# A change to a kernel

A Trainium2 kernel in raw Bass. Each change is traced through the code before it is run; then its result is given, and at the end why.

## The inputs

From the reference program:

~~~python
kernel_name = 'mk_seq_postln_d1_jaxref_r8_1cb8d7'
~~~

The reference program's inputs, by name, type and shape:

~~~text
L0_attn_hidden_states: float32 [4, 256, 256]
L0_attn_ln_w: float32 [256]
L0_attn_ln_b: float32 [256]
L0_attn_W_in: float32 [256, 1288]
L0_attn_dt_bias: float32 [8]
L0_attn_A_log: float32 [8]
L0_attn_D: float32 [8]
L0_attn_norm_w: float32 [512]
L0_attn_W_out: float32 [512, 256]
L0_attn_fc1_w: float32 [256, 1024]
L0_attn_fc1_b: float32 [1024]
L0_attn_fc2_w: float32 [1024, 256]
L0_attn_fc2_b: float32 [256]
L0_ffn_w_fc: float32 [640, 256]
L0_ffn_w_proj: float32 [256, 640]
~~~

## The kernel

This version passes the check below. Parts that the changes do not touch are left out, as marked.

~~~python
import concourse.bass as bass
from concourse import mybir
from contextlib import ExitStack
P = 128
D = 256
KD = D // P
T = 1024
NT = T // P
SEQS = 4
SL = T // SEQS
HALF = T // 2
TPH = HALF // P
NH = 8
HD = 64
GROUPS = 2
REP = NH // GROUPS
DI = NH * HD
KI = DI // P
F1 = 1024
KF = F1 // P
H2 = 640
KH = H2 // P
HP = (KH + 1) // 2
XD = GROUPS * HD + NH
WX = XD + GROUPS * HD
EPS = 1e-5
RING = 6
FSLOTS = 3
PAIRS = REP
# ... lines 30 to 68 stand in the diff
        elif kind != "SCAN":
            alloc.append(step)
            filled.append(step)
    return alloc, filled
def block_kernel(nc: bass.Bass, x, w_xdb, w_c, w_z, fc1, fc2, w_out, q_fc, q_proj, cols, rows, b2, out):
# ... lines 74 to 77 left out
    alloc, filled = psum_plan()
    BANK = {n: i % RING for i, n in enumerate(alloc)}
    USE = {n: i // RING for i, n in enumerate(alloc)}
    DONE = {n: i + 1 for i, n in enumerate(filled)}
    f_uses = [("T", 0, 0), ("T", 0, 1)] + [("FC1", 0, m) for m in range(KF)] + [("T", 1, 0), ("T", 1, 1)]
    f_uses += [("FC1", 1, m) for m in range(KF)] + [("FF1", s, m) for s in range(SEQS) for m in range(HP)]
    FUSE = {n: i for i, n in enumerate(f_uses)}
    hi_uses = []
    for h in range(2):
        hi_uses += [("BT", h)] + [("C", h, i) for i in range(PAIRS)] + [("CUMT", h)]
# ... lines 88 to 94 stand in the diff
        def sem(name):
            return ctx.enter_context(nc.semaphore(name))
# ... lines 97 to 106 stand in the diff
        xdt = sb("xdt", [P, 2, DI])
        yb = sb("yb", [P, PAIRS, SL])
        with (nc.sbuf_tensor("wx_hi", [P, KD, WX], f32r) as wx_hi, nc.sbuf_tensor("wx_lo", [P, KD, WX], f32r) as wx_lo,
              nc.sbuf_tensor("wc_hi", [P, KD, DI], f32r) as wc_hi, nc.sbuf_tensor("wc_lo", [P, KD, DI], f32r) as wc_lo,
              nc.sbuf_tensor("wz_hi", [P, KD, DI], f32r) as wz_hi, nc.sbuf_tensor("wz_lo", [P, KD, DI], f32r) as wz_lo):
# ... lines 112 to 117 stand in the diff
        ftmp = sb("ftmp", [P, FSLOTS, HALF])
        f1_hi, f1_lo = sb("f1_hi", [P, KD, F1], f32r), sb("f1_lo", [P, KD, F1], f32r)
        f2_hi, f2_lo = sb("f2_hi", [P, KF, D], f32r), sb("f2_lo", [P, KF, D], f32r)
        wo_hi, wo_lo = sb("wo_hi", [P, KI, D], f32r), sb("wo_lo", [P, KI, D], f32r)
        q1, q2 = sb("q1", [P, KD, H2], f32r), sb("q2", [P, KH, D], f32r)
# ... lines 123 to 137 stand in the diff
        sel = sb("sel", [40, NH, P], f32r)
        cumt = sb("cumt", [40, HALF], f32r)
# ... lines 140 to 146 stand in the diff
        mhalf = sb("mhalf", [P, 2])
        rstd = sb("rstd", [P, NT])
        mse = sb("mse", [P, SEQS, 2])
# ... lines 150 to 155 left out
        LNW, LNB, FB1, NW, DV = 0, KD, 2 * KD, 2 * KD + KF, 2 * KD + KF + KI
        banks = [ctx.enter_context(nc.psum_tensor(f"bank{i}", [P, 512], f32)) for i in range(RING)]
        ybank = [ctx.enter_context(nc.psum_tensor(f"ybank{i}", [P, DI], f32)) for i in range(2)]
        x_in = [sem(f"x_in{s}") for s in range(SEQS)]
# ... lines 160 to 177 left out
        psum_filled = sem("psum_filled")
# ... lines 179 to 196 left out
        sqs_ready = sem("sqs_ready")
        b2_ready = sem("b2_ready")
# ... lines 199 to 202 left out
        def wait_filled(eng, *name):
            eng.wait_ge(psum_filled, DONE[name])
# ... lines 205 to 261 left out
        def _(pe):
            def take(*name):
                if USE[name] > 0:
                    pe.wait_ge(bank_read[BANK[name]], USE[name])
                return banks[BANK[name]]
            def product(dst, lhs, rhs, n, start=True):
                steps = [(a, c, k) for k in range(n) for a, c in ((0, 0), (0, 1), (1, 0))]
                for i, (a, c, k) in enumerate(steps):
                    last = nc.tensor.matmul(dst, lhs(k)[a], rhs(k)[c], start=start and i == 0,
                                            stop=i == len(steps) - 1)
                return last
            def feat(k, c0=0, n=HALF):
                return feat_hi[:, k, c0:c0 + n], feat_lo[:, k, c0:c0 + n]
            def transposes(name, src, t0):
                dst = take(*name)
                for j in range(2):
                    for k in range(KD):
                        last = nc.tensor.transpose(dst[:, k * SL + j * P:k * SL + (j + 1) * P],
                                                   src[:, t0 + j, k * P:(k + 1) * P], ident[:])
                last.then_inc(psum_filled, 1)
            def x_transposes(h, b):
# ... lines 283 to 289 stand in the diff
                    pe.wait_ge(w_hi, 1)
                    pe.wait_ge(w_lo, 1)
                dst = take("XD", h, b)
                for j in range(2):
                    last = product(dst[:, j * XD:(j + 1) * XD], lambda k, c=(2 * b + j) * P: feat(k, c, P),
                                   lambda k: (wx_hi[:, k, 0:XD], wx_lo[:, k, 0:XD]), KD)
                last.then_inc(psum_filled, 1)
            def feature_major(name, hi, lo, c):
                product(take(*name)[:], lambda k: (hi[:, k, c:c + P], lo[:, k, c:c + P]), feat,
                        KD).then_inc(psum_filled, 1)
# ... lines 300 to 314 left out
            def weight_means():
                pe.wait_ge(absum_ready, 2)
                nc.tensor.matmul(take("AM")[:, 0:2], tri1[:, 1, :], absum[:], start=True, stop=True)\
                    .then_inc(psum_filled, 1)
            def sums_by_token(h):
                pe.wait_ge(dt_ready, h + 1)
                tri, one, da = tri1[:, 0, :], tri1[:, 1, :], dtw[:, 7, :, :]
                dst = take("CUMS", h)
                for b in range(2):
                    c = 2 * b * NH
                    nc.tensor.matmul(dst[:, c:c + NH], tri, da[:, 2 * b, :], start=True, stop=True)
                    nc.tensor.matmul(dst[:, c + NH:c + 2 * NH], one, da[:, 2 * b, :], start=True, stop=False)
                    last = nc.tensor.matmul(dst[:, c + NH:c + 2 * NH], tri, da[:, 2 * b + 1, :],
                                            start=False, stop=True)
                last.then_inc(psum_filled, 1)
            def sums_by_head(h):
                da = dtw[:, 7, :, :]
                dst = take("CUMT", h)
                for b in range(2):
                    c = b * SL
                    nc.tensor.matmul(dst[0:NH, c:c + SL], da[:, 2 * b, :], tri1[:].rearrange("p a c -> p (a c)"),
                                     start=True, stop=False)
# ... lines 337 to 343 stand in the diff
                        pe.wait_ge(sel_ready, 1)
                c0 = (s % 2) * SL
                dst = take("CB", s, i)
                for a in range(2):
# ... lines 348 to 364 stand in the diff
                if i == 0:
                    pe.wait_ge(xdt_ready, s + 1)
                if i % 2 == 0 and s > 0:
                    pe.wait_ge(y_read, 2 * s + i // 2 - 1)
                for a in range(2):
                    e = decay[:, n % ESLOTS, a, :]
                    head = slice((a * REP + i) * HD, (a * REP + i + 1) * HD)
                    dst = ybank[i // 2][a * HD:(a + 1) * HD, (i % 2) * SL:(i % 2 + 1) * SL]
                    nc.tensor.matmul(dst, xdt[:, 0, head], e[:, 0:SL], start=True, stop=False)
                    last = nc.tensor.matmul(dst[:, P:SL], xdt[:, 1, head], e[:, SL:BLK], start=False, stop=True)
                last.then_inc(y_summed, 1)
            def mlp_down(s, j):
                if s == 0 and j == 0:
                    pe.wait_ge(w_hi, 7)
                    pe.wait_ge(w_lo_pool, 4)
                    pe.wait_ge(b2_ready, 3)
                if j == 0 and s % 2 == 0:
                    pe.wait_ge(f_split, FUSE[("FC1", s // 2, KF - 1)] + 1)
                c = ((s % 2) * 2 + j) * P
                dst = take("FW", s, j)[:, 0:D]
                nc.tensor.matmul(dst, ones_r[:], b2_hl[:], start=True, stop=False)
                product(dst, lambda k: (g_hi[:, k, c:c + P], g_lo[:, k, c:c + P]),
                        lambda k: (f2_hi[:, k, :], f2_lo[:, k, :]), KF, start=False)
            def out_projection(s, j):
# ... lines 389 to 393 left out
                product(bank("FW", s, j)[:, D:2 * D],
                        lambda k: (yt_hi[:, k, j * P:(j + 1) * P], yt_lo[:, k, j * P:(j + 1) * P]),
                        lambda k: (wo_hi[:, k, :], wo_lo[:, k, :]), KI).then_inc(psum_filled, 1)
            def square_sums(s):
                pe.wait_ge(sqs_ready, 2 * s + 2)
# ... lines 399 to 405 stand in the diff
                pe.wait_ge(x1_ready, s + 1)
                transposes(("X1T", s), xs, 2 * s)
            def ternary_up(s, m2):
                if m2 == 0:
                    wait_read(pe, "X1T", s)
                    if s == 0:
                        pe.wait_ge(q_ready, 2)
                dst = take("FF1", s, m2)
                c = (s % 2) * SL
                for m in range(2 * m2, min(2 * m2 + 2, KH)):
                    for n in range(2 * KD):
                        last = nc.tensor.matmul(dst[:, (m % 2) * SL:(m % 2 + 1) * SL], q1[:, n // 2, m * P:(m + 1) * P],
                                                feat(n // 2, c, SL)[n % 2], start=n == 0, stop=n == 2 * KD - 1)
                last.then_inc(psum_filled, 1)
            def ternary_down(s, j):
                if j == 0:
                    pe.wait_ge(f_split, FUSE[("FF1", s, HP - 1)] + 1)
                dst = take("FF2", s, j)
                for n in range(2 * KH):
                    h = (h_hi, h_lo)[n % 2]
                    last = nc.tensor.matmul(dst[:, 0:D], h[:, s % 2, n // 2, j * P:(j + 1) * P], q2[:, n // 2, :],
                                            start=n == 0, stop=n == 2 * KH - 1)
                last.then_inc(psum_filled, 1)
            stages = {
# ... lines 430 to 436 stand in the diff
            for step in tensor_order():
                stages[step[0]](*step[1:])
        @block.scalar
        def _(act):
            def weight_hi(u):
                act.wait_ge(w_in[u], 16)
                if u == 7:
                    for k in range(KI):
                        last = nc.scalar.activation(piece_hi[u][:, k, :], staged(u)[:, k, :], ACT.Copy,
                                                    scale=colv[:, NW + k:NW + k + 1])
                else:
                    last = nc.scalar.activation(piece_hi[u], staged(u), ACT.Copy)
                last.then_inc(w_hi, 1)
# ... lines 450 to 454 left out
            def features(h, b):
                wait_filled(act, "T", h, b)
                f = f_slot("T", h, b)
                src = bank("T", h, b)
                for k in range(KD):
                    last = nc.scalar.activation(f[:, k * SL:(k + 1) * SL], src[:, k * SL:(k + 1) * SL], ACT.Identity,
                                                scale=colv[:, LNW + k:LNW + k + 1], bias=colv[:, LNB + k:LNB + k + 1])
                last.then_inc(done_with("T", h, b), 1)
            def token_major_x(h, b):
                wait_filled(act, "XD", h, b)
                nc.scalar.activation(xd[:, 2 * b:2 * b + 2, :],
# ... lines 466 to 471 stand in the diff
                wait_filled(act, "BT", h)
                for g in range(GROUPS):
                    for half in range(2):
                        last = nc.scalar.activation(b_hh[half * HD:(half + 1) * HD, g, :],
                                                    bank("BT", h)[g * HD:(g + 1) * HD, :], ACT.Copy)
                last.then_inc(hi_taken, 1)
            def c_features(h, i):
                wait_filled(act, "C", h, i)
                for g in range(GROUPS):
                    last = nc.scalar.activation(c_hl[0:HD, g, i, :], bank("C", h, i)[g * HD:(g + 1) * HD, :], ACT.Copy)
                last.then_inc(hi_taken, 1)
            def step_exponentials(h):
                act.wait_ge(u_abs, h + 1)
                nc.scalar.activation(dtw[:, 2, :, :], dtw[:, 1, :, :], ACT.Exp, scale=-1.0).then_inc(u_exp, 1)
            def gates(h, i):
                wait_filled(act, "Z", h, i)
                nc.scalar.activation(zs[:, i, :], bank("Z", h, i)[:], ACT.Silu).then_inc(done_with("Z", h, i), 1)
            def gelu(h, m):
                wait_filled(act, "FC1", h, m)
                nc.scalar.activation(f_slot("FC1", h, m), bank("FC1", h, m)[:], ACT.Gelu_apprx_tanh,
                                     bias=colv[:, FB1 + m:FB1 + m + 1]).then_inc(done_with("FC1", h, m), 1)
            def sums_out(h):
                wait_filled(act, "CUMS", h)
                nc.scalar.activation(cums[:], bank("CUMS", h)[:, 0:TPH * NH].rearrange("p (t n) -> p t n", t=TPH),
                                     ACT.Copy).then_inc(done_with("CUMS", h), 1)
                wait_filled(act, "CUMT", h)
                nc.scalar.activation(cumt[0:NH, :], bank("CUMT", h)[0:NH, :], ACT.Copy).then_inc(hi_taken, 1)
            def decays(s, i):
# ... lines 500 to 503 left out
                if s % 2 == 0 and i == 0:
                    wait_read(act, "CUMS", s // 2)
                if n >= ESLOTS:
                    act.wait_ge(y_summed, n - ESLOTS + 1)
                wait_filled(act, "CB", s, i)
                src = bank("CB", s, i)
                for a in range(2):
                    head = a * REP + i
                    e = decay[:, n % ESLOTS, a, :]
                    nc.scalar.activation(e[:, 0:SL], src[:, a * SL:(a + 1) * SL], ACT.Exp, scale=-1.0,
                                         bias=cums[:, t0, head:head + 1])
                    last = nc.scalar.activation(e[:, SL:BLK], src[:, a * SL + P:(a + 1) * SL], ACT.Exp, scale=-1.0,
                                                bias=cums[:, t0 + 1, head:head + 1])
                last.then_inc(done_with("CB", s, i), 1)
# ... lines 518 to 524 stand in the diff
                wait_filled(act, "SS", s)
                nc.scalar.activation(mse[:, s, :], bank("SS", s)[:, 0:4:2], ACT.Copy, scale=1.0 / DI, bias=EPS)\
                    .then_inc(done_with("SS", s), 1)
            def x1_features(s):
                wait_filled(act, "X1T", s)
                c = (s % 2) * SL
                nc.scalar.activation(feat_hi[:, :, c:c + SL], bank("X1T", s)[:].rearrange("p (k t) -> p k t", k=KD),
                                     ACT.Copy).then_inc(hi_taken, 1)
            def squared_relus(s):
                for m2 in range(HP):
                    name = ("FF1", s, m2)
                    wait_filled(act, *name)
                    w = SL * min(2, KH - 2 * m2)
                    f = f_slot(*name)[:, 0:w]
                    nc.scalar.activation(f, bank(*name)[:, 0:w], ACT.Relu).then_inc(done_with(*name), 1)
                    wait_read(act, *name)
                    nc.scalar.activation(f, f, ACT.Square).then_inc(h_ready, 1)
            def weight_sums():
                act.wait_ge(q_in, 32)
                for n in range(2):
                    if n > 0:
                        act.wait_ge(absum_ready, n)
                    nc.scalar.activation(q_below[:], q_raw[:, n, :], ACT.Abs, accum_out=absum[:, n:n + 1])\
# ... lines 548 to 550 left out
            act.dma_start(b2_row[:], b2).then_inc(b2_in, 16)
            weight_hi(0)
            act.wait_ge(vec_in, 32)
            nc.scalar.activation(expa[:], rowv[:, NH:2 * NH], ACT.Exp).then_inc(expa_ready, 1)
            features(0, 0)
# ... lines 556 to 608 stand in the diff
        @block.vector
        def _(dve):
            steps = [0]
# ... lines 612 to 617 left out
            def statistics(tiles):
                marks = [mark(nc.vector.bn_stats(st[:, t, :], xs[:, t, :])) for t in tiles]
                for t, m in zip(tiles, marks):
# ... lines 621 to 623 left out
            def normalise(t, dst):
                return nc.vector.tensor_scalar(dst, xs[:, t, :], mv[:, t, 0:1], rstd[:, t:t + 1],
                                               ALU.subtract, ALU.mult)
            def first_norm_statistics(s):
                dve.wait_ge(x_in[s], 16)
                statistics((2 * s, 2 * s + 1))
            def first_norm(s):
                dve.wait_ge(rstd_ready, s + 1)
# ... lines 632 to 638 stand in the diff
                if u == 7:
                    for k in range(KI):
                        last = nc.vector.scalar_tensor_tensor(piece_lo[u][:, k, :], staged(u)[:, k, :],
# ... lines 642 to 652 left out
            def features(h, b):
                wait_read(dve, "T", h, b)
# ... lines 655 to 657 left out
            def step_inputs(h):
                for b in range(2):
                    wait_read(dve, "XD", h, b)
                if h == 0:
                    dve.wait_ge(vec_in, 32)
                link(nc.vector.tensor_tensor(dtw[:, 0, :, :], xd[:, :, XD - NH:XD],
                                             rowv[:, 0:NH].unsqueeze(1).broadcast_to([P, TPH, NH]), ALU.add))
                nc.vector.scalar_tensor_tensor(dtw[:, 1, :, :], dtw[:, 0, :, :], -1.0, dtw[:, 0, :, :], ALU.mult,
                                               ALU.max).then_inc(u_abs, 1)
# ... lines 667 to 683 left out
            def b_features(h):
                dve.wait_ge(hi_taken, HI[("BT", h)])
# ... lines 686 to 688 left out
                        last = nc.vector.tensor_tensor(b_ll[r, g, :], bank("BT", h)[g * HD:(g + 1) * HD, :],
                                                       b_hh[r, g, :].bitcast(f32), ALU.subtract)
                last.then_inc(done_with("BT", h), 1)
            def c_features(h, i):
                dve.wait_ge(hi_taken, HI[("C", h, i)])
                for g in range(GROUPS):
                    last = nc.vector.tensor_tensor(c_hl[HD:P, g, i, :], bank("C", h, i)[g * HD:(g + 1) * HD, :],
                                                   c_hl[0:HD, g, i, :].bitcast(f32), ALU.subtract)
                last.then_inc(done_with("C", h, i), 1)
            def ternary_means():
                wait_filled(dve, "AM")
                link(nc.vector.tensor_scalar(am[:], bank("AM")[:, 0:2], 1.0 / (D * H2), 1e-5, ALU.mult, ALU.max))
                nc.vector.tensor_tensor(am11[:], am[:, 0:1], am[:, 0:1], ALU.mult).then_inc(done_with("AM"), 1)
# ... lines 702 to 711 left out
            def gelu_parts(h, m):
                wait_read(dve, "FC1", h, m)
                split_f(("FC1", h, m), g_hi[:, m, :], g_lo[:, m, :], f_of("FC1", h, m))
            def sums_out(h):
                dve.wait_ge(hi_taken, HI[("CUMT", h)])
                nc.vector.tensor_tensor(cumt[32:32 + NH, :], bank("CUMT", h)[0:NH, :], cumt[0:NH, :].bitcast(f32),
                                        ALU.subtract).then_inc(done_with("CUMT", h), 1)
            def weighted_scores(s, i):
                n = s * PAIRS + i
                wait_read(dve, "CB", s, i)
                for a in range(2):
                    wait_filled(dve, "G", s, i, a)
                    e = decay[:, n % ESLOTS, a, :]
                    nc.vector.tensor_tensor(e, bank("G", s, i, a)[:, 0:BLK], e, ALU.mult)\
                        .then_inc(done_with("G", s, i, a), 1)
            def gated(s, k):
                tokens = slice((s % 2) * SL, (s % 2 + 1) * SL)
                pairs = slice(2 * k, 2 * k + 2)
                dve.wait_ge(y_summed, s * PAIRS + 2 * k + 2)
# ... lines 731 to 747 left out
            def joined(s):
# ... lines 749 to 755 left out
                for j in range(2):
                    t = 2 * s + j
                    dve.wait_ge(dve_step, marks[j])
                    nc.vector.scalar_tensor_tensor(xs[:, t, :], bank("FW", s, j)[:, D:2 * D], rsy[:, t:t + 1],
                                                   xs[:, t, :], ALU.mult, ALU.add).then_inc(done_with("FW", s, j), 1)
            def second_norm_statistics(s):
                for j in range(2):
                    wait_read(dve, "FW", s, j)
                statistics((2 * s, 2 * s + 1))
            def second_norm(s):
                dve.wait_ge(rstd_ready, NORMS.index(("second", s)) + 1)
                for j in range(2):
                    last = normalise(2 * s + j, xs[:, 2 * s + j, :])
                last.then_inc(x1_ready, 1)
            def x1_features(s):
                dve.wait_ge(hi_taken, HI[("X1T", s)])
                c = (s % 2) * SL
                nc.vector.tensor_tensor(feat_lo[:, :, c:c + SL], bank("X1T", s)[:].rearrange("p (k t) -> p k t", k=KD),
                                        feat_hi[:, :, c:c + SL].bitcast(f32), ALU.subtract)\
                    .then_inc(done_with("X1T", s), 1)
            def squared_parts(s):
                if s >= 2:
                    wait_filled(dve, "FF2", s - 2, 1)
                for m2 in range(HP):
                    dve.wait_ge(h_ready, s * HP + m2 + 1)
                    m = slice(2 * m2, min(2 * m2 + 2, KH))
                    w = SL * (m.stop - m.start)
                    split_f(("FF1", s, m2), h_hi[:, s % 2, m, :], h_lo[:, s % 2, m, :],
                            f_of("FF1", s, m2)[:, 0:w].rearrange("p (k t) -> p k t", t=SL))
            def output_sums(s):
# ... lines 786 to 796 left out
            def outputs(s):
                dve.wait_ge(rstd_ready, NORMS.index(("third", s)) + 1)
                for t in (2 * s, 2 * s + 1):
                    normalise(t, xs[:, t, :]).then_inc(out_ready, 1)
            first_norm_statistics(0)
            weight_lo(0)
# ... lines 803 to 806 left out
            weight_lo(1)
# ... lines 808 to 811 left out
            nc.vector.tensor_copy(ones_r[:], tri1[0:64, 1, :]).then_inc(b2_ready, 1)
            nc.vector.tensor_copy(b2_hl[0:1, :], b2_row[:]).then_inc(b2_ready, 1)
            dve.wait_ge(b2_ready, 2)
# ... lines 815 to 824 stand in the diff
                b_features(h)
                for i in range(PAIRS):
                    c_features(h, i)
                step_sizes(h)
                if h == 0:
                    first_norm_statistics(2)
# ... lines 831 to 876 stand in the diff
            outputs(2)
            squared_parts(3)
            output_sums(3)
            outputs(3)
        @block.gpsimd
        def _(pool):
            def rstd_of(kind, s):
                n = NORMS.index((kind, s))
                pool.wait_ge(var_ready, n + 1)
                nc.gpsimd.tensor_scalar(vare[:, n, :], mv[:, 2 * s:2 * s + 2, 1], EPS, None, ALU.add)\
                    .then_inc(eps_added, 1)
                pool.wait_ge(eps_added, n + 1)
                nc.gpsimd.tensor_tensor(rstd[:, 2 * s:2 * s + 2], vare[:, n, :], mhalf[:], ALU.pow)\
                    .then_inc(rstd_ready, 1)
            def weight_lo(u):
                pool.wait_ge(w_hi, u + 1)
                nc.gpsimd.tensor_tensor(piece_lo[u], staged(u), piece_hi[u].bitcast(f32), ALU.subtract)\
                    .then_inc(w_lo_pool, 1)
            def stepped_x(s):
# ... lines 896 to 899 left out
                if s > 0:
                    pool.wait_ge(y_summed, s * PAIRS)
# ... lines 902 to 910 left out
            def mask(s, i):
                n = s * PAIRS + i
                for a in range(2):
                    wait_read(pool, "G", s, i, a)
                    e = decay[:, n % ESLOTS, a, :].rearrange("p (k t) -> p k t", t=P)[:, 0:3:2, :]
                    last = nc.gpsimd.affine_select(out=e, in_=e, compare_op=ALU.is_ge, fill=0.0, base=0,
                                                   pattern=[[0, 2], [1, P]], channel_multiplier=-1)
# ... lines 918 to 926 stand in the diff
                nc.gpsimd.tensor_tensor(rsy[:, 2 * s:2 * s + 2], mse[:, s, :], mhalf[:], ALU.pow).then_inc(rsy_ready, 1)
            nc.gpsimd.memset(mhalf[:], -0.5)
            nc.gpsimd.memset(ident[:], 0.0).then_inc(zeroed, 1)
            nc.gpsimd.memset(tri1[:], 1.0).then_inc(zeroed, 1)
# ... lines 931 to 936 left out
            nc.gpsimd.affine_select(out=tri1[:, 0, :], in_=tri1[:, 0, :], compare_op=ALU.is_ge, fill=0.0, base=0,
# ... lines 938 to 943 left out
            rstd_of("first", 0)
            rstd_of("first", 1)
            weight_lo(3)
            weight_lo(4)
            rstd_of("first", 2)
# ... lines 949 to 974 stand in the diff
    import numpy as np
    import concourse.bacc as bacc
# ... lines 977 to 979 left out
    xb0, b0, c0, dt0 = DI, DI + P, DI + 2 * P, 2 * DI + 2 * P
    def paired(m):
        return m.reshape(-1, GROUPS, REP, HD).transpose(0, 2, 1, 3).reshape(-1, DI)
    arrays = {
        "x": a["attn_hidden_states"].reshape(T, D),
        "w_xdb": np.concatenate([w[:, xb0:xb0 + P], w[:, dt0:dt0 + NH], w[:, b0:b0 + P]], axis=1),
        "w_c": paired(w[:, c0:c0 + DI]),
# ... lines 987 to 1005 left out
~~~

## The check

Each version is built for the chip and then run in the instruction-level simulator with its race detector on. The run must end, and the outputs must be finite and agree with the reference within bounds. A version can fail by a data race, a semaphore race, a deadlock, NaN or inf, wrong values, a read of memory that it has not written, or a refusal by the build. The simulator fills memory that was never written with NaN and refuses most reads of bytes that still belong to an earlier tile. The race detector takes semaphore waits and drains, with what follows from them, as order. Queue order serves between TensorE's matmuls and transposes, except in the row-tile case below; on another engine it does not order a compute instruction's write after an earlier compute instruction's read, whatever the distance. It also counts as data races, when nothing orders them, two engines on one PSUM bank and 32-partition quadrant, reads included; two matmuls from different row tiles of one tiling mode into one bank and quadrant; and two Pool instructions in which different Q7 cores both read or both write the same 16 partitions, the cores being counted from each operand's start partition. A wait on an engine's compute instruction covers its earlier compute instructions. Most reads of SBUF or PSUM bytes last written under another tensor's name are refused, padding included.

## Change 1, to the kernel above

~~~diff
--- before.py
+++ after.py
@@ -30,39 +30,42 @@
 ESLOTS = 4
 BLK = SL + P
 def tensor_order():
-    def in_projection(h):
-        return ([("XD", h, 0), ("XD", h, 1), ("XT", h)] + [("AM",)] * (h == 0) + [("BT", h)] + [("C", h, i) for i in range(PAIRS)]
-                + [("Z", h, i) for i in range(PAIRS)])
-    def up(h, ms):
-        return [("FC1", h, m) for m in ms]
-    def mixer(s, after_last_scan):
-        return ([("SC", s, 1), ("SC", s, 2), ("SCAN", s, 0), ("SC", s, 3), ("SCAN", s, 1), ("SCAN", s, 2),
-                 ("DOWN", s, 0), ("SCAN", s, 3)] + after_last_scan
-                + [("DOWN", s, 1), ("OUT", s, 0), ("SS", s), ("OUT", s, 1)])
+    def pair(s, i):
+        return [("G", s, i, 0), ("G", s, i, 1)]
+    def sums_of_decays(s):
+        return [("CB", s, i) for i in range(PAIRS)]
     def ternary_up(s):
         return [("FF1", s, m) for m in range(HP)]
     def ternary_down(s):
         return [("FF2", s, j) for j in range(2)]
-    order = [("T", 0, 0), ("T", 0, 1)] + in_projection(0)
-    order += up(0, range(6)) + [("CUMS", 0), ("CUMT", 0)] + up(0, range(6, KF)) + [("T", 1, 0), ("T", 1, 1)]
-    order += [("SC", 0, 0)] + mixer(0, [("SC", 1, 0)])
-    nxt = in_projection(1)
-    order += mixer(1, nxt[0:2]) + nxt[2:]
-    order += up(1, range(6)) + [("CUMS", 1), ("CUMT", 1)] + up(1, range(6, KF))
-    order += [("X1T", 0), ("X1T", 1), ("SC", 2, 0)]
-    order += ternary_up(0) + mixer(2, [("SC", 3, 0)]) + ternary_down(0)
-    order += ternary_up(1) + mixer(3, []) + [("X1T", 2)] + ternary_down(1) + ternary_up(2)
-    order += [("X1T", 3)] + ternary_down(2) + ternary_up(3) + ternary_down(3)
+    order = [("T", 0, 0), ("T", 0, 1)]
+    for h in range(2):
+        s0, s1 = 2 * h, 2 * h + 1
+        if h == 0:
+            order += [("XD", h, 0), ("XD", h, 1)]
+        order += [("XT", h)] + [("AM",)] * (h == 0) + [("BT", h)]
+        order += [("C", h, i) for i in range(PAIRS)] + [("Z", h, i) for i in range(PAIRS)]
+        order += [("FC1", h, 0), ("FC1", h, 1), ("CUMS", h), ("CUMT", h), ("FC1", h, 2), ("FC1", h, 3)]
+        order += sums_of_decays(s0) + pair(s0, 0) + [("FC1", h, 4)] + pair(s0, 1) + [("FC1", h, 5), ("SCAN", s0, 0)]
+        order += pair(s0, 2) + [("FC1", h, 6), ("SCAN", s0, 1)] + pair(s0, 3) + [("FC1", h, 7), ("SCAN", s0, 2)]
+        order += sums_of_decays(s1) + [("SCAN", s0, 3)] + pair(s1, 0) + [("DOWN", s0, 0)] + pair(s1, 1)
+        order += [("OUT", s0, 0), ("SS", s0), ("SCAN", s1, 0), ("DOWN", s0, 1), ("OUT", s0, 1)]
+        if h == 0:
+            order += [("T", 1, 0), ("T", 1, 1)] + pair(s1, 2) + [("SCAN", s1, 1)] + pair(s1, 3)
+            order += [("SCAN", s1, 2), ("XD", 1, 0), ("XD", 1, 1), ("SCAN", s1, 3)]
+            order += [("DOWN", s1, 0), ("DOWN", s1, 1), ("OUT", s1, 0), ("SS", s1), ("OUT", s1, 1)]
+        else:
+            order += [("X1T", 0)] + pair(s1, 2) + [("SCAN", s1, 1)] + ternary_up(0) + pair(s1, 3)
+            order += [("X1T", 1), ("SCAN", s1, 2)] + ternary_down(0) + ternary_up(1) + [("SCAN", s1, 3)]
+            order += [("DOWN", s1, 0), ("DOWN", s1, 1), ("X1T", 2)] + ternary_down(1)
+            order += [("OUT", s1, 0), ("SS", s1), ("OUT", s1, 1)]
+    order += ternary_up(2) + [("X1T", 3)] + ternary_down(2) + ternary_up(3) + ternary_down(3)
     return order
 def psum_plan():
     alloc, filled = [], []
     for step in tensor_order():
         kind = step[0]
-        if kind == "SC":
-            tiles = [("CB",) + step[1:], ("G",) + step[1:] + (0,), ("G",) + step[1:] + (1,)]
-            alloc += tiles
-            filled += tiles
-        elif kind == "DOWN":
+        if kind == "DOWN":
             alloc.append(("FW",) + step[1:])
         elif kind == "OUT":
             filled.append(("FW",) + step[1:])
@@ -88,7 +91,7 @@
     hi_uses += [("X1T", s) for s in range(SEQS)]
     HI = {n: i + 1 for i, n in enumerate(hi_uses)}
     NORMS = [("first", s) for s in range(SEQS)] + [("second", 0), ("second", 1), ("second", 2), ("third", 0),
-                                                   ("second", 3), ("third", 1), ("third", 2), ("third", 3)]
+                                                   ("third", 1), ("second", 3), ("third", 2), ("third", 3)]
     with ExitStack() as ctx:
         def sb(name, shape, dt=f32):
             return ctx.enter_context(nc.sbuf_tensor(name, shape, dt))
@@ -97,10 +100,9 @@
         with nc.sbuf_tensor("q_raw", [P, 2, KD * H2], f32) as q_raw:
             pass
         decay = sb("decay", [P, ESLOTS, 2, BLK])
-        with nc.sbuf_tensor("xn", [P, TPH, D], f32) as xn, nc.sbuf_tensor("q_below", [P, KD * H2], f32) as q_below:
+        with nc.sbuf_tensor("q_below", [P, KD * H2], f32) as q_below:
             pass
         yt_hi, yt_lo = sb("yt_hi", [P, KI, SL], f32r), sb("yt_lo", [P, KI, SL], f32r)
-        sb("q_below_end", [P, KD * H2 + TPH * D - 2 * KI * SL])
         with nc.sbuf_tensor("stage", [P, 3, F1], f32) as stage:
             pass
         sq = sb("sq", [P, PAIRS, SL])
@@ -112,6 +114,7 @@
             pass
         h_hi, h_lo = sb("h_hi", [P, 2, KH, SL], f32r), sb("h_lo", [P, 2, KH, SL], f32r)
         sb("w_in_end", [P, 2 * KD * (WX + 2 * DI) - 4 * KH * SL])
+        xn = sb("xn", [P, 2, 2, D])
         xs = sb("xs", [P, NT, D])
         feat_hi = sb("feat_hi", [P, KD, HALF], f32r)
         feat_lo = sb("feat_lo", [P, KD, HALF], f32r)
@@ -123,15 +126,15 @@
         b_hh = sb("b_hh", [P, GROUPS, HALF], f32r)
         b_ll = sb("b_ll", [P, GROUPS, HALF], f32r)
         c_hl = sb("c_hl", [P, GROUPS, PAIRS, HALF], f32r)
+        with nc.sbuf_tensor("b2_row", [1, D], f32) as b2_row:
+            pass
         xt = sb("xt", [P, HALF])
         zs = sb("zs", [P, PAIRS, HALF])
         xd = sb("xd", [P, TPH, XD])
         g_hi, g_lo = sb("g_hi", [P, KF, HALF], f32r), sb("g_lo", [P, KF, HALF], f32r)
         colv = sb("colv", [P, 2 * KD + KF + KI + PAIRS])
         rowv = sb("rowv", [P, 2 * NH])
-        b2_row = sb("b2_row", [1, D])
         b2_hl = sb("b2_hl", [64, D], f32r)
-        ones_r = sb("ones_r", [64, P], f32r)
         ident = sb("ident", [P, P])
         tri1 = sb("tri1", [P, 2, P])
         sel_f = sb("sel_f", [40, NH])
@@ -140,7 +143,7 @@
         cums = sb("cums", [P, TPH, NH])
         dtw = sb("dtw", [P, 8, TPH, NH])
         expa = sb("expa", [P, NH])
-        sqs = sb("sqs", [P, 2, SL])
+        ones_r = sb("ones_r", [64, P], f32r)
         st = sb("st", [P, NT, 6])
         mv = sb("mv", [P, NT, 2])
         vare = sb("vare", [P, 3 * SEQS, 2])
@@ -283,7 +286,7 @@
                 if h == 0 and b == 0:
                     pe.wait_ge(consts, 1)
                 pe.wait_ge(xn_ready, 2 * h + b + 1)
-                transposes(("T", h, b), xn, 2 * b)
+                transposes(("T", h, b), xn[:, b, :, :], 0)
             def token_major_x(h, b):
                 pe.wait_ge(f_split, FUSE[("T", h, b)] + 1)
                 if h == 0 and b == 0:
@@ -337,7 +340,7 @@
                     last = nc.tensor.matmul(dst[0:NH, c + P:c + SL], da[:, 2 * b + 1, :], tri1[:, 0, :],
                                             start=False, stop=True)
                 last.then_inc(psum_filled, 1)
-            def scores(s, i):
+            def decay_sums(s, i):
                 if s % 2 == 0 and i == 0:
                     wait_read(pe, "CUMT", s // 2)
                     if s == 0:
@@ -348,17 +351,17 @@
                     last = nc.tensor.matmul(dst[:, a * SL:(a + 1) * SL], sel[:, a * REP + i, :],
                                             cumt[:, c0:c0 + SL], start=True, stop=True)
                 last.then_inc(psum_filled, 1)
-                for a in range(2):
-                    dst = take("G", s, i, a)
-                    for key in range(2):
-                        keys = slice(c0 + key * P, c0 + (key + 1) * P)
-                        queries = slice(c0 + key * P, c0 + SL)
-                        place = slice(0, SL) if key == 0 else slice(SL, BLK)
-                        nc.tensor.matmul(dst[:, place], b_hh[:, a, keys], c_hl[:, a, i, queries],
-                                         start=True, stop=False)
-                        last = nc.tensor.matmul(dst[:, place], b_ll[:, a, keys], c_hl[:, a, i, queries],
-                                                start=False, stop=True)
-                    last.then_inc(psum_filled, 1)
+            def scores(s, i, a):
+                c0 = (s % 2) * SL
+                dst = take("G", s, i, a)
+                for key in range(2):
+                    keys = slice(c0 + key * P, c0 + (key + 1) * P)
+                    queries = slice(c0 + key * P, c0 + SL)
+                    place = slice(0, SL) if key == 0 else slice(SL, BLK)
+                    nc.tensor.matmul(dst[:, place], b_hh[:, a, keys], c_hl[:, a, i, queries], start=True, stop=False)
+                    last = nc.tensor.matmul(dst[:, place], b_ll[:, a, keys], c_hl[:, a, i, queries],
+                                            start=False, stop=True)
+                last.then_inc(psum_filled, 1)
             def scan(s, i):
                 n = s * PAIRS + i
                 pe.wait_ge(masked, n + 1)
@@ -399,7 +402,7 @@
                 dst = take("SS", s)
                 for j in range(2):
                     for k in range(2):
-                        last = nc.tensor.matmul(dst[:, 2 * j:2 * j + 2], sqs[:, k, j * P:(j + 1) * P], tri1[:, 1, 0:2],
+                        last = nc.tensor.matmul(dst[:, 2 * j:2 * j + 2], sq[:, 2 * k, j * P:(j + 1) * P], tri1[:, 1, 0:2],
                                                 start=k == 0, stop=k == 1)
                 last.then_inc(psum_filled, 1)
             def x1_transposes(s):
@@ -430,7 +433,8 @@
                 "T": x_transposes, "XD": token_major_x, "C": c_features, "Z": z_features, "FC1": mlp_up,
                 "XT": lambda h: feature_major(("XT", h), wx_hi, wx_lo, 0),
                 "BT": lambda h: feature_major(("BT", h), wx_hi, wx_lo, XD),
-                "AM": weight_means, "CUMS": sums_by_token, "CUMT": sums_by_head, "SC": scores, "SCAN": scan,
+                "AM": weight_means, "CUMS": sums_by_token, "CUMT": sums_by_head, "CB": decay_sums,
+                "G": scores, "SCAN": scan,
                 "DOWN": mlp_down, "OUT": out_projection, "SS": square_sums, "X1T": x1_transposes,
                 "FF1": ternary_up, "FF2": ternary_down,
             }
@@ -466,6 +470,8 @@
                                      bank("XD", h, b)[:, 0:2 * XD].rearrange("p (t n) -> p t n", t=2),
                                      ACT.Copy).then_inc(done_with("XD", h, b), 1)
             def x_features(h):
+                if h == 0:
+                    act.wait_ge(b2_ready, 3)
                 wait_filled(act, "XT", h)
                 nc.scalar.activation(xt[:], bank("XT", h)[:], ACT.Copy).then_inc(done_with("XT", h), 1)
             def b_features(h):
@@ -518,7 +524,7 @@
             def squares(s, k):
                 act.wait_ge(yg_ready, 2 * s + k + 1)
                 if s > 0:
-                    act.wait_ge(sqs_ready, 2 * s + k - 1)
+                    wait_filled(act, "SS", s - 1)
                 nc.scalar.activation(sq[:, 2 * k:2 * k + 2, :], yb[:, 2 * k:2 * k + 2, :], ACT.Square)\
                     .then_inc(sq_ready, 1)
             def mean_squares(s):
@@ -556,53 +562,62 @@
             weight_hi(1)
             features(0, 1)
             for h in range(2):
-                token_major_x(h, 0)
-                if h == 0:
+                s0, s1 = 2 * h, 2 * h + 1
+                if h == 0:
+                    token_major_x(0, 0)
                     weight_sums()
-                token_major_x(h, 1)
-                if h == 0:
+                    token_major_x(0, 1)
                     weight_hi(2)
                 x_features(h)
                 b_features(h)
+                if h == 1:
+                    step_exponentials(h)
                 for i in range(PAIRS):
                     c_features(h, i)
-                step_exponentials(h)
-                if h == 0:
+                if h == 0:
+                    step_exponentials(h)
                     weight_hi(3)
                     weight_hi(4)
                 for i in range(PAIRS):
                     gates(h, i)
                 if h == 0:
                     weight_hi(5)
-                for m in range(6):
+                gelu(h, 0)
+                gelu(h, 1)
+                if h == 0:
+                    weight_hi(6)
+                sums_out(h)
+                gelu(h, 2)
+                gelu(h, 3)
+                if h == 0:
+                    weight_hi(7)
+                for i in range(PAIRS):
+                    decays(s0, i)
+                for m in range(4, KF):
                     gelu(h, m)
-                sums_out(h)
-                for m in range(6, KF):
-                    gelu(h, m)
+                squares(s0, 0)
+                for i in range(PAIRS):
+                    decays(s1, i)
+                    if i == 2:
+                        squares(s0, 1)
+                mean_squares(s0)
                 if h == 0:
                     features(1, 0)
                     features(1, 1)
-                    weight_hi(6)
-                    weight_hi(7)
+                    squares(1, 0)
+                    token_major_x(1, 0)
+                    token_major_x(1, 1)
+                    squares(1, 1)
+                    mean_squares(1)
                 else:
                     x1_features(0)
+                    squared_relus(0)
                     x1_features(1)
-                for s in (2 * h, 2 * h + 1):
-                    if s % 2 == 0:
-                        decays(s, 0)
-                    if s == 2:
-                        squared_relus(0)
-                    for i in range(1, PAIRS):
-                        decays(s, i)
-                        if i == 3:
-                            squares(s, 0)
-                    if s % 2 == 0:
-                        decays(s + 1, 0)
-                    squares(s, 1)
-                    mean_squares(s)
-                    if s == 2:
-                        squared_relus(1)
-            x1_features(2)
+                    squares(3, 0)
+                    squared_relus(1)
+                    squares(3, 1)
+                    x1_features(2)
+                    mean_squares(3)
             squared_relus(2)
             x1_features(3)
             squared_relus(3)
@@ -632,7 +647,7 @@
                 if s >= 2:
                     wait_filled(dve, "T", 0, s - 2)
                 for j in range(2):
-                    last = normalise(2 * s + j, xn[:, 2 * (s % 2) + j, :])
+                    last = normalise(2 * s + j, xn[:, s % 2, j, :])
                 last.then_inc(xn_ready, 1)
             def weight_lo(u):
                 dve.wait_ge(w_hi, u + 1)
@@ -815,10 +830,10 @@
             nc.vector.tensor_tensor(b2_hl[32:33, :], b2_row[:], b2_hl[0:1, :].bitcast(f32), ALU.subtract)\
                 .then_inc(b2_ready, 1)
             for h in range(2):
+                s0, s1 = 2 * h, 2 * h + 1
                 if h == 0:
                     weight_lo(2)
-                step_inputs(h)
-                if h == 0:
+                    step_inputs(0)
                     ternary_means()
                     ternary_weights(0)
                     ternary_weights(1)
@@ -831,46 +846,56 @@
                     first_norm_statistics(3)
                     first_norm(2)
                     first_norm(3)
-                for m in range(6):
-                    gelu_parts(h, m)
+                gelu_parts(h, 0)
+                gelu_parts(h, 1)
                 sums_out(h)
-                for m in range(6, KF):
-                    gelu_parts(h, m)
+                gelu_parts(h, 2)
+                gelu_parts(h, 3)
+                if h == 0:
+                    weight_lo(7)
+                weighted_scores(s0, 0)
+                weighted_scores(s0, 1)
+                weighted_scores(s0, 2)
+                gelu_parts(h, 4)
+                weighted_scores(s0, 3)
+                gelu_parts(h, 5)
+                gated(s0, 0)
+                gelu_parts(h, 6)
+                gelu_parts(h, 7)
+                gated(s0, 1)
+                weighted_scores(s1, 0)
+                weighted_scores(s1, 1)
+                joined(s0)
+                weighted_scores(s1, 2)
+                second_norm_statistics(s0)
                 if h == 0:
                     features(1, 0)
+                    weighted_scores(1, 3)
                     features(1, 1)
-                    weight_lo(7)
+                    second_norm(0)
+                    gated(1, 0)
+                    gated(1, 1)
+                    step_inputs(1)
+                    joined(1)
+                    second_norm_statistics(1)
+                    second_norm(1)
                 else:
                     x1_features(0)
+                    squared_parts(0)
+                    weighted_scores(3, 3)
+                    second_norm(2)
                     x1_features(1)
-                    squared_parts(0)
-                for s in (2 * h, 2 * h + 1):
-                    if s % 2 == 0:
-                        weighted_scores(s, 0)
-                    if s % 2 == 1:
-                        second_norm_statistics(s - 1)
-                    if s == 3:
-                        output_sums(0)
-                        squared_parts(1)
-                    for i in range(1, PAIRS):
-                        weighted_scores(s, i)
-                        if i == 1 and s % 2 == 1:
-                            second_norm(s - 1)
-                        if i == 2 and s == 3:
-                            outputs(0)
-                    gated(s, 0)
-                    if s % 2 == 0:
-                        weighted_scores(s + 1, 0)
-                    gated(s, 1)
-                    joined(s)
-                if h == 0:
-                    second_norm_statistics(1)
-                    second_norm(1)
+                    gated(3, 0)
+                    output_sums(0)
+                    outputs(0)
+                    squared_parts(1)
+                    gated(3, 1)
+                    x1_features(2)
+                    output_sums(1)
+                    outputs(1)
+                    joined(3)
             second_norm_statistics(3)
             second_norm(3)
-            x1_features(2)
-            output_sums(1)
-            outputs(1)
             squared_parts(2)
             x1_features(3)
             output_sums(2)
@@ -918,9 +943,7 @@
                 last.then_inc(masked, 1)
             def squares(s, k):
                 pool.wait_ge(sq_ready, 2 * s + k + 1)
-                if s > 0 and k == 0:
-                    wait_filled(pool, "SS", s - 1)
-                nc.gpsimd.tensor_tensor(sqs[:, k, :], sq[:, 2 * k, :], sq[:, 2 * k + 1, :], ALU.add)\
+                nc.gpsimd.tensor_tensor(sq[:, 2 * k, :], sq[:, 2 * k, :], sq[:, 2 * k + 1, :], ALU.add)\
                     .then_inc(sqs_ready, 1)
             def mixer_scale(s):
                 wait_read(pool, "SS", s)
@@ -949,26 +972,28 @@
             rstd_of("first", 3)
             weight_lo(5)
             weight_lo(6)
-            for s in range(SEQS):
-                if s % 2 == 0:
-                    mask(s, 0)
-                stepped_x(s)
-                if s % 2 == 1:
-                    rstd_of("second", s - 1)
-                mask(s, 1)
-                if s == 3:
+            for h in range(2):
+                s0, s1 = 2 * h, 2 * h + 1
+                stepped_x(s0)
+                for i in range(PAIRS):
+                    mask(s0, i)
+                squares(s0, 0)
+                stepped_x(s1)
+                mask(s1, 0)
+                squares(s0, 1)
+                mask(s1, 1)
+                mixer_scale(s0)
+                mask(s1, 2)
+                rstd_of("second", s0)
+                mask(s1, 3)
+                squares(s1, 0)
+                if h == 1:
                     rstd_of("third", 0)
-                mask(s, 2)
-                mask(s, 3)
-                squares(s, 0)
-                if s % 2 == 0:
-                    mask(s + 1, 0)
-                squares(s, 1)
-                mixer_scale(s)
-                if s == 1:
-                    rstd_of("second", 1)
-            rstd_of("second", 3)
-            rstd_of("third", 1)
+                squares(s1, 1)
+                if h == 1:
+                    rstd_of("third", 1)
+                mixer_scale(s1)
+                rstd_of("second", s1)
             rstd_of("third", 2)
             rstd_of("third", 3)
 def kernel(**inputs):
~~~

### Trace

1. Inventory in diff order.
- `tensor_order` is rewritten: CB and G become separate steps and, with SCAN, are spread among FC1. `psum_plan` follows.
- NORMS swaps `("third", 1)` and `("second", 3)`.
- SBUF: `xn` leaves the overlay, `q_below_end` and `sqs` go, `b2_row` overlays `xt`, `ones_r` moves.
- Transposes read `xn[:, b]`. `scores` splits in two. SS reads `sq[:, 2 * k]`.
- ACT: `x_features(0)` waits `b2_ready` 3, squares wait SS, and the main order changes.
- DVE: the xn index and the main order change.
- Pool: squares add in place, and `stepped_x` comes before `mask(s0, 0)`.

2. Space, in floats per partition. Out go `q_below_end` 1280+1024-2048 = 256, `sqs` 512 and `b2_row` 256, 1024 in all. In comes `xn` 2*2*256 = 1024. Net growth is 0. `q_below` (1280) lies inside yt_hi plus yt_lo (2048), and `b2_row` (256) inside `xt` (512).

3. Is `b2_row` overwritten too early? Its last printed reader is the `b2_hl[32:33, :]` subtraction, which makes `b2_ready` 3. ACT waits for 3 before writing all of `xt`. DVE reaches that subtraction before its h loop, needing only early pieces. No cycle arises there, and `xt` is fully written under its own name.

4. `q_below` now overlaps yt_hi. Gated writes come after `dve.wait_ge(y_summed, ...)`. That chain runs SCAN, `masked`, the G reads on DVE, hence DVE's earlier `ternary_weights`. For `decay` over `q_raw`, `decays(0,0)` needs CB(0,0) filled, and PE waits for the CUMT read by DVE's `sums_out(0)`, after the ternary weights. Both overlays are ordered.

5. The in-place squares. ACT writes `sq[:, 2k:2k+2]`, Pool waits `sq_ready` 2s+k+1 and writes `sq[:, 2k]`, PE waits `sqs_ready` 2s+2 and reads slices 0 and 2. For s=1, ACT waits SS(0) filled, which follows both Pool adds and the PE reads. Dtype stays f32 in SBUF. The recurrence closes at `wait_filled(act, "SS", s - 1)`.

6. PSUM ring, six banks: take n needs the read of n-6. Indices for h=0: FC1 0,1 = 15,16; CUMS 17, CUMT 18; FC1 2,3 = 19,20; CB(0) 21-24; G(0,0) 25,26; FC4 27; G(0,1) 28,29; FC5 30; G(0,2) 31,32; FC6 33; G(0,3) 34,35; FC7 36; CB(1) 37-40; G(1,0) 41,42; FW(0,0) 43; G(1,1) 44,45; SS 46; FW(0,1) 47; T 48,49; G(1,2) 50,51; G(1,3) 52,53; XD 54,55; FW(1) 56,57; SS 58.

7. Can the first half stall? Take 36 needs FC5 read; gelu 5 needs only the split of FC2. Gelu 7 needs `gelu_parts(0,4)`, behind `weighted_scores(0,2)`, which needs 31,32, already issued. Take 40 needs G(0,3,0) read, by `weighted_scores(0,3)`, after part 4. Take 43 needs CB(1,0) read: `decays(1,0)` follows `squares(0,0)`, needing `gated(0,0)` and `y_summed` 2, both available after SCAN(0,1). Take 46 needs `decays(1,3)`, behind `squares(0,1)` and `y_summed` 4, both following SCAN(0,3).

8. SS(0) also needs `sqs_ready` 2. Pool's order is stepped_x(1), mask(1,0), squares(0,1); mask(1,0) needs G(1,0), 41 and 42, already filled. Take 49 needs FW(0,0) read: `joined(0)` follows `weighted_scores(1,1)` (44,45 filled) and `mixer_scale(0)`, behind mask(1,1). OUT(0,1) precedes T. Takes 54,55 need ACT features; XD(1,1) also needs the T(1,1) split, behind `weighted_scores(1,3)`, which needs 52,53. All advance.

9. Second half, numbered on: FW(2,0) 97, FW(2,1) 101, X1T0 102, G(3,2) 103,104, FF1(0) 105-107, G(3,3) 108,109, X1T1 110, FF2(0) 111,112, FF1(1) 113-115, FW(3) 116,117, X1T2 118, FF2(1) 119,120, SS3 121. Take 103 needs joined(2), before weighted_scores(3,2). Take 117 needs FF2(0,0) read by `output_sums(0)`, behind `gated(3,0)`, `y_summed` 14, given by SCAN(3,1). FF2(1) needs squared_parts(1), behind outputs(0): Pool reaches third 0 after squares(3,0), whose ACT input is ready. SS3 needs squares(3,1), no later PE step. Take 122 needs joined(3), after OUT(3,1). No cycle.

10. Counters. Pool's rstd order is first 0-3, second 0,1,2, third 0,1, second 3, third 2,3, equal to the new NORMS. DVE's statistics follow the same order. `hi_taken` order on ACT stays BT, C, CUMT, X1T 0-3. `f_uses` order matches the DVE splits: FC1 0-7, T(1), FC1, FF1.

11. Half-1 overwrites. `token_major_x(1,0)` rewrites `xd` after XD(1,0) filled, behind SCAN(1,2), which waits `masked`, so Pool's stepped_x(1) is over. `step_inputs(1)` on DVE follows `gated(1,1)`, `y_summed` 8, with the same cover. Transposes into feat come after FC1(0,7) on PE. `x1_features(2)` waits X1T2, after ternary_up(0) has read the same columns. `xn[:, b]` is rewritten only after `wait_filled(dve, "T", 0, s - 2)`.

12. Split PE steps. G(0,0) no longer follows its own CB directly, but `c0` is recomputed and the CUMT wait stays on the earlier CB. `b_hh` and `c_hl` were read-complete for PE at CUMT, since DVE's `sums_out` follows its b and c work. SCAN(1,0) waits `y_read` 1 and SCAN(1,2) waits 2, given by gated(0,0) and gated(0,1).

13. The moved `stepped_x(0)`. `stage` (3072 floats) is overlaid by sq, xdt and yb, 1024 each; if slots go by u % 3, piece 7 sits under `xdt`. Before, mask(0,0) preceded stepped_x(0) and waited on DVE behind `weight_lo(7)`. Now only printed `weight_lo(6)` (w_hi 7) precedes it. Is piece 7 protected? The four opening lines of `stepped_x` (896-899) and the slot rule are left out. If they wait for the eighth high and fourth DVE low part, the order holds without a cycle: ACT does weight_hi(7) after gelu 3, DVE weight_lo(7) before its first scores. The printed lines show no race.

14. Weighing. Space, counters, ring and overlays close. The riskiest printed new access is `xt` over `b2_row`, closed by `act.wait_ge(b2_ready, 3)`. The open doubt is stepped_x(0) against piece 7, a possible data race resting on unseen waits. The forecast is a pass, with a data race as the main alternative.

Verdict before the run: it passes the check (chance of passing: 68 in 100).

### Result

The version passed the check.

## Why change 1 passed

A near version was refused by the build:

~~~text
AssertionError: ran out of SBUF while allocating tensor vare (dt.float32[128, 12, 2]); need 96B, have 0B (base=229344, top=229344)
  line 1025, in kernel: block_kernel(nc, *args, out)
  line 148, in block_kernel: vare = sb("vare", [P, 3 * SEQS, 2])
  line 97, in sb: return ctx.enter_context(nc.sbuf_tensor(name, shape, dt))
~~~

From that version to this one:

~~~diff
--- before.py
+++ after.py
@@ -127,4 +127,6 @@
         b_ll = sb("b_ll", [P, GROUPS, HALF], f32r)
         c_hl = sb("c_hl", [P, GROUPS, PAIRS, HALF], f32r)
+        with nc.sbuf_tensor("b2_row", [1, D], f32) as b2_row:
+            pass
         xt = sb("xt", [P, HALF])
         zs = sb("zs", [P, PAIRS, HALF])
@@ -142,5 +144,4 @@
         dtw = sb("dtw", [P, 8, TPH, NH])
         expa = sb("expa", [P, NH])
-        b2_row = sb("b2_row", [1, D])
         ones_r = sb("ones_r", [64, P], f32r)
         st = sb("st", [P, NT, 6])
@@ -470,4 +471,6 @@
                                      ACT.Copy).then_inc(done_with("XD", h, b), 1)
             def x_features(h):
+                if h == 0:
+                    act.wait_ge(b2_ready, 3)
                 wait_filled(act, "XT", h)
                 nc.scalar.activation(xt[:], bank("XT", h)[:], ACT.Copy).then_inc(done_with("XT", h), 1)
~~~

The easiest break was space. The change gives `xn` its own 4096 bytes per partition (2·2·256 floats). It recovers 1024 from `q_below_end`, 2048 from `sqs` and 1024 by laying `b2_row` over `xt`, so net growth is 0. The near version kept `b2_row = sb("b2_row", [1, D])` as its own tensor. That costs 1024 bytes although it has one row, since the allocator reserves a row's bytes on all partitions. Its build stopped at `vare`: "need 96B, have 0B". That is 12·2·4 bytes, with base and top both at 229344. The refusal is settled by the message.

The overlay then needs an order: `x_features(0)` on ACT writes all of `xt`, where DVE reads `b2_row`. `act.wait_ge(b2_ready, 3)` supplies it, because the third increment sits on the `b2_hl[32:33, :]` subtraction, the last printed reader, and a wait on an engine's compute instruction covers its earlier compute instructions. DVE issues that subtraction before its `for h in range(2)` loop, so no printed line makes it depend on `xt`. The overlay without the wait was not run; the near run shows only the cost of no overlay.

On a chip. No chip run of this version is shown, and a pass in the simulator leaves that open.

The trace in hindsight. The forecast was right. Step 2 decided the space: 256 + 512 + 256 floats out, 1024 in, recounted. Step 3 closed the order on `xt`. The bank numbers, the `y_summed` values 8 and 14, the `y_read` values and the NORMS order recount as written. Step 2 compared with the passing kernel and formed no total, which suffices because the net is 0. Step 13 rested on the unseen opening of `stepped_x` and a guessed slot rule; the pass settles for the checker that piece 7 and `xdt` do not race. Step 12 took the increments of `y_read`, and step 8 part of `joined`, from left-out lines.

To carry over. When a change gives a buffer its own SBUF space in a nearly full kernel, balance every tensor added and removed in bytes per partition, counting a one-row tensor at its full row size. For each overlay that pays for it, find the wait that puts the old name's last reader before the new name's first write.
